# A change to a kernel

A Trainium2 kernel in raw Bass. Each change is traced through the code before it is run; then its result is given, and at the end why.

## The inputs

From the reference program:

~~~python
kernel_name = 'mk_conv_seq_d2_conv_nchw512_80eca2'
~~~

The reference program's inputs, by name, type and shape:

~~~text
x: float32 [8, 512, 32, 32]
L0_conv_Wq: float32 [512, 512]
L0_conv_bq: float32 [512]
L0_conv_Wk: float32 [512, 512]
L0_conv_bk: float32 [512]
L0_conv_Wv: float32 [512, 512]
L0_conv_bv: float32 [512]
L0_conv_Wo: float32 [512, 512]
L0_conv_bo: float32 [512]
L0_conv_gamma: float32 [512]
L0_conv_beta: float32 [512]
L1_conv_gamma: float32 [512]
L1_conv_beta: float32 [512]
L1_conv_w_qkv: float32 [1536, 512]
L1_conv_b_qkv: float32 [1536]
L1_conv_w_proj: float32 [512, 512]
L1_conv_b_proj: float32 [512]
~~~

## The kernel

This version passes the check below. Parts that the changes do not touch are left out, as marked.

~~~python
from contextlib import ExitStack
import numpy as np
import concourse.bass as bass
from concourse import mybir
F32 = mybir.dt.float32
F32R = mybir.dt.float32r
BF16 = mybir.dt.bfloat16
ALU = mybir.AluOpType
ACT = mybir.ActivationFunctionType
AX_X = mybir.AxisListType.X
B, C, N = 8, 512, 1024
P = 128
HEADS = 8
D = C // HEADS
CT = C // P
NT = N // P
HALF = 512
NH = N // HALF
GROUPS = 32
GC = C // GROUPS
EPS = 1e-5
XT_SLOTS = 4
SLOTS = 3
GRAN = 16
HI, LO = 0, 1
THREE = ((HI, HI), (HI, LO), (LO, HI))
class Arena:
    def __init__(self, tensor, size):
        self.tensor, self.size, self.at = tensor, size, 0
    def take(self, *shape):
        n = int(np.prod(shape))
        assert self.at + n <= self.size, (self.at, n, self.size)
        view = self.tensor[:, self.at:self.at + n]
        self.at += n
        if len(shape) > 1:
            names = "abcdef"[:len(shape)]
            view = view.rearrange(f"p ({' '.join(names)}) -> p {' '.join(names)}",
                                  **dict(zip(names[1:], shape[1:])))
        return view
def f(ap):
    return ap.bitcast(F32)
def build(nc, x, wq_t, wv_t, wk, wo_t, bq0, bv0, bk0, bo0, gamma0, beta0, gamma1, beta1, w1, bqkv1, bproj1, out):
    y_dram = nc.dram_tensor("y_dram", [B, C, N], F32).ap()
    xn_dram = nc.dram_tensor("xn_dram", [B, P, 2, CT, N], F32R).ap()
    w1_dram = nc.dram_tensor("w1_dram", [GRAN, P, 2, CT, P], F32R).ap()
# ... lines 46 to 48 left out
    def rows(w):
        return w.rearrange("(j p) m -> p j m", p=P)
    def column(v):
        return v.rearrange("(j p) -> p j", p=P)
    with ExitStack() as ctx:
        def sb(name, shape, dt):
            return ctx.enter_context(nc.sbuf_tensor(name, shape, dt))
        def sem(name):
            return ctx.enter_context(nc.semaphore(name))
        R_SIZE, A_SIZE = 265 * 128, 64 * 256
# ... lines 59 to 83 left out
        q_hl, k_hl = r1.take(2, 2, N), r1.take(2, 2, N)
        mx = r1.take(N)
        ones_r = r1.take(P)
        hid = r1.take(2, CT, N)
# ... lines 88 to 97 left out
        SMALL = 676
# ... lines 99 to 101 left out
        ones64 = s.take(D)
        max2 = s.take(2, NT, NH)
        max_cols = s.take(2, D)
        mean_var = s.take(CT, B, 2)
# ... lines 106 to 124 left out
        psum = [ctx.enter_context(nc.psum_tensor(f"psum{i}", [P, 2, HALF], F32)) for i in range(4)]
        def bank(i):
            return psum[i // 2][:, i % 2, :]
        w_loaded = [sem("w_loaded0"), sem("w_loaded1")]
        consts_loaded = sem("consts_loaded")
# ... lines 130 to 173 left out
        q_free = [sem("q_free0"), sem("q_free1")]
        k_copied = sem("k_copied")
        k_step = sem("k_step")
        v_first_full, v_first_done = sem("v_first_full"), sem("v_first_done")
        sums_full, sums_copied = sem("sums_full"), sem("sums_copied")
        sums_inverted = sem("sums_inverted")
        turn_full, turn_read = sem("turn_full"), sem("turn_read")
        next_norm_ready = sem("next_norm_ready")
        xn_made = sem("xn_made")
        xn_hi_done = sem("xn_hi_done")
        xn_lo_done = sem("xn_lo_done")
        xn_split = sem("xn_split")
        xn_stored = [sem("xn_stored0"), sem("xn_stored1")]
        xn_loaded = sem("xn_loaded")
        work_full = sem("work_full")
        work_free = sem("work_free")
        qk_hi_done = sem("qk_hi_done")
        max_ready = sem("max_ready")
        scores_full = sem("scores_full")
        probs_ready = sem("probs_ready")
        pv_done = sem("pv_done")
        sum_step = sem("sum_step")
        last_sums = sem("last_sums")
        o_ready = sem("o_ready")
        o_normed = sem("o_normed")
        hid_hi_done = sem("hid_hi_done")
        hid_lo_done = sem("hid_lo_done")
        res_loaded = sem("res_loaded")
        res_scaled = sem("res_scaled")
        out_stored = [sem("out_stored0"), sem("out_stored1")]
        block = ctx.enter_context(nc.Block())
        T0, U0, A0, RING0 = NT, NT + CT, NT + 2 * CT, NT + 3 * CT
        G_S, T_S, U_S, A_S, SPLITS = NT, NT + CT, NT + 2 * CT, NT + 3 * CT, NT + 4 * CT
        G0 = [min(g, CT - 2) * P for g in range(CT)]
        AHEAD = 3
        U_STEPS = 5
        def ring_bank(t):
            return bank(4 + t % 4)
        def k_bank(half):
            return psum[2 * half][:, 1 - half]
        def q_bank(half):
            return psum[3 - half][:, half]
        PAIRS = CT
        QK, MAXES = 2 * NH, NT * NH
        Q_OF, K_OF = 0, 1
        QK_ORDER = ((K_OF, 0), (K_OF, 1), (Q_OF, 0), (Q_OF, 1))
        K_STEPS, K_COPIES = 2, 3
        WORK0 = 2 * MAXES
        NEXT = 2 * MAXES
        WORK = PAIRS * NEXT + NT + CT * NH
        assert WORK % 2 == 0 and WORK0 % 2 == 0
        def qk_used(b, p):
            return (b * PAIRS + p + 2) * QK
        def proj_used(b, t, last):
            before = (PAIRS - 1) * NEXT if last else PAIRS * NEXT + NT
            return b * WORK + (WORK0 + before + t)
        FIRST_MADE = NH * CT
        STORED = CT // 2 * 2 * 16
        ONE = 1
        ADDS = 2 * (NT - 1)
        PIECES = 2 * CT
        NORMED0 = HID0 = ONE + NH
        def slot_row(i):
            return i - SLOTS if i >= SLOTS else NT - SLOTS + (i - NT) % SLOTS
        def proj_tiles(last):
            if last:
                return [(o, half) for half in range(NH) for o in range(CT)]
            return [(o, half) for o in range(CT) for half in range(NH)]
        SCALE = 1.0 / float(np.sqrt(D))
        LAST_SUMS = ONE + (B * PAIRS - 1) * ADDS
        class Tally:
            def __init__(self):
                self.base, self.n, self.started = 0, 0, False
            def start(self, b):
                self.base, self.n, self.started = b * WORK, WORK0, True
            def next(self):
                self.n += 1
                return self.base + self.n, bank(6 + self.n % 2)
            def next_pair(self):
                self.n += 2
                return self.base + self.n
            def upto(self, n=0):
                return self.base + self.n - n
        def mirror(part, i):
            n = CT - 1 - i
            of = bank(part)[:, 0:n * P].rearrange("p (g c) -> p g c", c=P)
            return gs[:, part, i + 1:CT, i * P:(i + 1) * P], of
        @block.sync
        def _(sp):
            for h in range(NH):
                sp.dma_start(x32[:, :, h * HALF:(h + 1) * HALF], x_v[0, :, :, h * HALF:(h + 1) * HALF]).then_inc(x_loaded[h], 16)
            weights = (wv_t, wq_t, wo_t, wk)
            for w in range(2):
                sp.dma_start(w32[:, w], rows(weights[w])).then_inc(w_loaded[w], 16)
            for i, (to, of) in enumerate((
                    (bias_rows[:, 0], bq0.rearrange("(a n) -> a n", a=1).to_broadcast([P, C])),
                    (bias_rows[:, 1], bv0.rearrange("(a n) -> a n", a=1).to_broadcast([P, C])))):
                sp.dma_start(to, of).then_inc(consts_loaded, 16)
            for to, of in ((bo_c, bo0), (bk_c, bk0), (g0_c, gamma0), (b0_c, beta0), (g1_c, gamma1), (b1_c, beta1),
                           (bp_c, bproj1), (bqkv_c, bqkv1)):
# ... lines 274 to 278 left out
            def store_y(b):
                for h in range(NH):
                    sp.wait_ge(y_ready, b * NH * CT + (h + 1) * CT)
                    sp.dma_start(y_v[b, :, :, h * HALF:(h + 1) * HALF], y32[:, h]).then_inc(y_stored[h], 16)
            def x_free(b):
                sp.wait_ge(x_lo_done, (b + 1) * CT)
                sp.wait_ge(ring_full, b * RING0 + NT)
# ... lines 286 to 297 left out
            def pieces(first, n):
                return f(w1_dram[first:first + n].rearrange("g p a j m -> p g (a j m)"))
            def load_stream(slot, first):
                sp.dma_start(f(w_s[:, slot].rearrange("p g a j m -> p g (a j m)")), pieces(first, 2)).then_inc(ws_loaded[slot], 16)
            def load_y(tb, first=False):
                if not first:
                    sp.wait_ge(xn_stored[1], (tb - 1) * STORED)
                sp.dma_start(y_row, y_v[tb, :, 0]).then_inc(y_loaded[0], 16)
# ... lines 306 to 311 left out
            for half in out_stored:
                sp.sem_inc(half, ONE)
            load_y(1, True)
            sp.wait_ge(qk_hi_done, QK)
            load_stream(1, 4)
            def batch1(b, last, stage):
                sp.wait_ge(qk_hi_done, qk_used(b, 0))
                load_stream(0, 6)
                sp.wait_ge(qk_hi_done, qk_used(b, 1))
                load_stream(1, 10 if last else 0)
                if stage:
                    load_y(b + 2)
                sp.wait_ge(qk_hi_done, qk_used(b, 2))
                load_stream(0, 8)
                if not last:
                    for half in xn_stored:
                        sp.wait_ge(half, (b + 1) * STORED)
                    sp.dma_start(f(xn), f(xn_dram[b + 1])).then_inc(xn_loaded, 16)
                    sp.wait_ge(qk_hi_done, qk_used(b, 3))
                    load_stream(1, 10)
                sp.wait_ge(pv_done, ONE + (b + 1) * PAIRS * NT)
                if last:
                    sp.wait_ge(sum_step, LAST_SUMS + NT - 1)
                    sp.wait_ge(last_sums, NT - 1)
                else:
                    sp.wait_ge(sum_step, ONE + (b + 1) * PAIRS * ADDS)
                sp.dma_start(res32, y_v[b]).then_inc(res_loaded, 16)
                for o in range(CT):
                    sp.wait_ge(work_free, proj_used(b, proj_tiles(last).index((o, NH - 1)) + 1, last))
                    sp.dma_start(out_v[b, :, o], res32[:, o]).then_inc(out_stored[o // 2], 16)
                    if not last and o % 2:
                        load_stream(o // 2, 2 + o // 2 * 2)
# ... lines 344 to 350 left out
        def _(pool):
# ... lines 352 to 359 left out
            mid = eye_wide[:, C - P:C]
            pool.affine_select(out=mid, in_=mid, compare_op=ALU.not_equal, fill=1.0, base=0,
                               pattern=[[-1, P]], channel_multiplier=1).then_inc(pool_step, 1)
            pool.wait_ge(pool_step, 8)
            pool.affine_select(out=eye, in_=eye, compare_op=ALU.not_equal, fill=1.0, base=0,
                               pattern=[[-1, P]], channel_multiplier=1).then_inc(pool_step, 1)
            for h in range(2):
                pool.wait_ge(pool_step, 9 + h)
                pool.affine_select(out=mask[D * h:D * h + 32, :, :], in_=mask[D * h:D * h + 32, :, :],
                                   compare_op=ALU.not_equal, fill=-1.0, base=0,
                                   pattern=[[-1, NT], [0, P]], channel_multiplier=1).then_inc(pool_step, 1)
            blocks = group_avg.rearrange("p (g c) -> p g c", c=GC)
            pool.wait_ge(pool_step, 11)
            pool.affine_select(out=blocks, in_=blocks, compare_op=ALU.is_ge, fill=0.0, base=0,
                               pattern=[[-GC, P // GC], [0, GC]], channel_multiplier=1).then_inc(pool_step, 1)
            pool.wait_ge(pool_step, 12)
            pool.affine_select(out=blocks, in_=blocks, compare_op=ALU.is_ge, fill=0.0, base=GC - 1,
                               pattern=[[GC, P // GC], [0, GC]], channel_multiplier=-1).then_inc(pool_step, 1)
            pool.wait_ge(pool_step, 13)
            pool.sem_inc(consts_ready, 1)
            with pool.Fori(0, GRAN) as g:
                pool.dma_start(gran32, w1[g]).then_inc(gran_loaded, 16)
# ... lines 382 to 387 left out
                pool.wait_ge(gran_stored, g * 16 + 16)
            pool.sem_inc(sum_step, ONE)
            pool.wait_ge(y_full, B * NH * CT)
            pool.memset(f(ones_r), 1.0).then_inc(pads_ready, 1)
            def split_rows(tb):
                pool.dma_start(p_sum, y_v[tb, :, 1:3]).then_inc(y_loaded[1], 16)
                for j in range(CT):
                    pool.wait_ge(xn_hi_done, FIRST_MADE + (tb - 1) * CT + j + 1)
                    pool.tensor_tensor(raw[j].bitcast(F32R), raw[j], f(hi_slot[:, j % 2]), ALU.subtract).then_inc(xn_split, 1)
                    pool.wait_ge(xn_split, (tb - 1) * CT + j + 1)
                    pool.dma_start(f(xn_dram[tb, :, HI, j]), f(hi_slot[:, j % 2])).then_inc(xn_stored[j % 2], 16)
                    pool.dma_start(f(xn_dram[tb, :, LO, j]), raw[j]).then_inc(xn_stored[j % 2], 16)
                    if j == 0:
                        pool.wait_ge(xn_stored[0], (tb - 1) * STORED + STORED // 2)
                        pool.dma_start(y_row, y_v[tb, :, 3]).then_inc(y_loaded[2], 16)
            pool.wait_ge(norm_ready, 1)
            split_rows(1)
            def batch1(b, last, stage):
                for half in xn_stored:
                    pool.wait_ge(half, (b if last else b + 1) * STORED)
                for p in range(PAIRS):
                    last_pair = last and p == PAIRS - 1
                    pairs = b * PAIRS + p
                    for i in range(1, NT):
                        for half in range(1 if last_pair else NH):
                            cols = slice(half * HALF, (half + 1) * HALF)
                            if i == 1 and half == 0:
                                pool.wait_ge(sums_full, ONE + pairs)
                            pool.wait_ge(probs_ready, ONE + pairs * 2 * NT + 2 * i + half + 1)
                            pool.wait_ge(sum_step, ONE + pairs * ADDS + (i - 1 if last_pair else 2 * (i - 1) + half))
                            pool.tensor_tensor(p_sum[:, :, cols], probs[:, 0, :, cols] if i == 1 else p_sum[:, :, cols],
                                               probs[:, i % SLOTS, :, cols], ALU.add).then_inc(sum_step, 1)
                if stage:
                    pool.wait_ge(sums_full, ONE + (b + 1) * PAIRS)
                    split_rows(b + 2)
# ... lines 423 to 427 left out
        def _(act):
            def hi(to, of):
                act.activation(to, of, ACT.Copy).then_inc(hi_done, 1)
            def w_hi(w):
                act.wait_ge(w_loaded[w % 2], 16 * (w // 2 + 1))
                act.activation((w_v, w_q, w_o, w_k)[w][:, HI], w32[:, w % 2], ACT.Copy).then_inc(w_hi_done, 1)
            def xt_hi(b, n, first=False):
                act.wait_ge(ring_full, b * RING0 + n + 1)
                if not first or n >= XT_SLOTS:
                    act.wait_ge(xt_used, b * NT + n - XT_SLOTS + 1)
                hi(xt[:, n % XT_SLOTS, HI], ring_bank(n))
            def batch(b, first, last):
                for n in range(0 if first else AHEAD, NT):
                    xt_hi(b, n, first)
                    if 3 <= n < 3 + CT:
                        if n == 3:
                            for h in range(NH):
                                act.wait_ge(x_loaded[h], b * 16 + 16)
                            if not first:
                                act.wait_ge(y_full, b * NH * CT)
                        act.activation(xs[:, HI, n - 3], x32[:, n - 3], ACT.Copy).then_inc(x_hi_done, 1)
                    if first and n in (3, 5):
                        w_hi(n // 2 - 1)
# ... lines 451 to 453 left out
                for i in range(2):
                    act.wait_ge(mirror_full, b * 4 + 2 * i + 1)
                    act.activation(*mirror(HI, i), ACT.Copy).then_inc(mirror_hi_done, 1)
                if first:
                    w_hi(2)
# ... lines 459 to 482 left out
            batch(B - 1, False, True)
            work = Tally()
            def norm_first(u):
                j, half = u % CT, u // CT
                cols = slice(half * HALF, (half + 1) * HALF)
                act.wait_ge(xn_made, u + 1)
                act.activation(xn[:, HI, j, cols], y_first[:, j, cols], ACT.Copy).then_inc(xn_hi_done, 1)
            def norm_row(tb, j, scale, bias):
                made = FIRST_MADE + (tb - 1) * CT + j + 1
                act.wait_ge(y_loaded[(0, 1, 1, 2)[j]], tb * 16)
                act.activation(raw[j], raw[j], ACT.Identity, scale=scale, bias=bias).then_inc(xn_made, 1)
                act.wait_ge(xn_made, made)
                if j >= 2:
                    act.wait_ge(xn_stored[j % 2], (tb - 1) * STORED + STORED // 2)
                act.activation(hi_slot[:, j % 2], raw[j], ACT.Copy).then_inc(xn_hi_done, 1)
            def q_hi(pair, par, i, made):
                half = QK_ORDER[i][1]
                act.wait_ge(q_full[half], made + 1)
                act.activation(q_hl[:, par, HI, half * HALF:(half + 1) * HALF], q_bank(half), ACT.Identity,
                               bias=bqkv_c[:, pair:pair + 1]).then_inc(qk_hi_done, 1)
            def k_copies(pair, i, made):
                half = QK_ORDER[i][1]
                ps = k_bank(half)
                act.wait_ge(k_full[half], made + 1)
                act.activation(k_hi[half], ps, ACT.Identity,
                               bias=bqkv_c[:, CT + pair:CT + pair + 1]).then_inc(qk_hi_done, 1)
                if half == 0:
                    if not isinstance(made, int):
                        act.wait_ge(k_free[1], made)
                    act.activation(k_raw[:, 0:P], ps[:, 0:P], ACT.Identity, scale=0.0, bias=nbk_c[:, pair:pair + 1])
                else:
                    act.wait_ge(k_free[0], made + 1)
                    act.wait_ge(k_copied, made * K_COPIES + 1)
                    act.activation(k_raw[:, 0:P], k_raw[:, HALF:HALF + P], ACT.Copy).then_inc(k_copied, 1)
                    act.wait_ge(k_copied, made * K_COPIES + 2)
                act.activation(k_raw[:, P:P + HALF], ps, ACT.Copy).then_inc(k_copied, 1)
            def qk_hi(pair, par, i, made):
                if QK_ORDER[i][0] == K_OF:
                    k_copies(pair, i, made)
                else:
                    q_hi(pair, par, i, made)
            def copy_sums(b, p):
                pairs = b * PAIRS + p
                act.wait_ge(o_normed, NORMED0 + pairs * NH)
                act.wait_ge(sums_full, ONE + pairs + 1)
                act.activation(recip, psum[1][:, :, :], ACT.Copy).then_inc(sums_copied, 1)
            def hid_hi(b, pair, h):
                cols = slice(h * HALF, (h + 1) * HALF)
                act.wait_ge(o_normed, NORMED0 + b * PAIRS * NH + pair * NH + h + 1)
                act.activation(hid[:, HI, pair, cols], o32s[:, pair % 2, cols], ACT.Identity,
                               bias=bqkv_c[:, 2 * CT + pair:2 * CT + pair + 1]).then_inc(hid_hi_done, 1)
            for i, (v, root) in enumerate(((bn_var, bn_scale), (gn_in, gn_tmp))):
                act.wait_ge(var_ready, i + 1)
                act.activation(root, v, ACT.Sqrt).then_inc(root_ready, 1)
            act.activation(unused, eye[:, 0:CT], ACT.Exp)
            act.sem_inc(probs_ready, ONE)
            act.sem_inc(o_ready, ONE)
            act.sem_inc(sums_copied, ONE)
            act.wait_ge(norm_ready, 1)
            for u in range(FIRST_MADE):
                norm_first(u)
            for i in range(QK):
                qk_hi(0, 0, i, 0)
            for i in range(NT):
                act.wait_ge(v_first_full, i + 1)
                act.activation(v_t[:, i], bank(i % CT), ACT.Copy).then_inc(v_first_done, 1)
                if i % 2:
                    norm_row(1, i // 2, xn_scale[:, i // 2, 1:2], xn_bias[:, i // 2, 1:2])
            def batch1(b, last, stage):
                work.start(b)
                for p in range(PAIRS):
                    more = p < PAIRS - 1 or not last
                    par, pairs = (p + 1) % 2, b * PAIRS + p
                    for i in range(QK):
                        if more:
                            qk_hi((p + 1) % PAIRS, par, i, pairs + 1)
                        if p and i == 2:
                            copy_sums(b, p - 1)
                        if p >= 2 and i == 2:
                            for h in range(NH):
                                hid_hi(b, p - 2, h)
                    for i in range(NT):
                        before = slot_row(i)
                        for half in range(NH):
                            cols = slice(half * HALF, (half + 1) * HALF)
                            act.wait_ge(scores_full, pairs * 2 * NT + 2 * i + half + 1)
                            if i < SLOTS and p == 0:
                                if i == 0 and half == 0:
                                    act.wait_ge(pv_done, ONE + pairs * NT)
                                    act.wait_ge(sum_step, ONE + pairs * ADDS)
                                if i < NH and half == 0:
                                    act.wait_ge(out_stored[i], ONE + b * CT // 2 * 16)
                                if i == SLOTS - 1 and half == 0:
                                    for stored in xn_stored:
                                        act.wait_ge(stored, (b if last else b + 1) * STORED)
                            elif i < SLOTS:
                                if half == 0:
                                    act.wait_ge(pv_done, ONE + (pairs - 1) * NT + before + 1)
                                act.wait_ge(sum_step, ONE + (pairs - 1) * ADDS + 2 * (before - 1) + half + 1)
                            else:
                                if half == 0:
                                    act.wait_ge(pv_done, ONE + pairs * NT + before + 1)
                                if more:
                                    act.wait_ge(sum_step, ONE + pairs * ADDS + 2 * (max(before, 1) - 1) + half + 1)
                                else:
                                    act.wait_ge((sum_step, last_sums)[half], (LAST_SUMS, 0)[half] + max(before, 1))
                            act.activation(probs[:, i % SLOTS, :, cols], psum[half][:, :, :], ACT.Exp,
                                           scale=SCALE).then_inc(probs_ready, 1)
                        if p and not more and i in (2, 3):
                            hid_hi(b, p - 1, i - 2)
                    if more:
                        for _ in range(MAXES):
                            work.next_pair()
                    act.wait_ge(hid_lo_done, ONE + pairs * NH)
                    act.wait_ge(pv_done, ONE + (pairs + 1) * NT)
                    act.activation(o32s[:, p % 2], psum[2][:, :, :].rearrange("p a n -> p (a n)"), ACT.Copy).then_inc(o_ready, 1)
                if not last:
                    for h in range(NH):
                        hid_hi(b, PAIRS - 2, h)
                def norm_rows(js):
                    for j in js:
                        norm_row(b + 2, j, next_norm[:, 0, j:j + 1], next_norm[:, 1, j:j + 1])
                if stage:
                    act.wait_ge(sum_step, ONE + (b * PAIRS + PAIRS - 1) * ADDS + 2 * (2 * SLOTS - 1))
                    act.wait_ge(next_norm_ready, 2 * b + 2)
                    norm_rows(range(1))
                if not last:
                    copy_sums(b, PAIRS - 1)
                for h in range(NH):
                    hid_hi(b, PAIRS - 1, h)
                act.wait_ge(res_loaded, (b + 1) * 16)
# ... lines 614 to 623 left out
        def _(dve):
            def split_w(w):
                to = (w_v, w_q, w_o, w_k)[w]
                dve.wait_ge(w_hi_done, w + 1)
                dve.tensor_tensor(to[:, LO], w32[:, w % 2], f(to[:, HI]), ALU.subtract).then_inc(w_lo_done, 1)
            dve.wait_ge(consts_ready, 1)
            FIRST, STEPS = 4, 2 * CT + 1
            def lo(to, of, hi_part):
                dve.tensor_tensor(to, of, f(hi_part), ALU.subtract).then_inc(lo_done, 1)
            def xt_lo(b, n):
                dve.wait_ge(hi_done, b * SPLITS + n + 1)
                to = xt[:, n % XT_SLOTS]
                lo(to[:, LO], ring_bank(n), to[:, HI])
            def batch_stats(b):
                for j in range(CT):
                    dve.bn_aggr(mean_var[:, j, b], stats[:, j, b * NH:(b + 1) * NH].rearrange("p a k -> p (a k)")).then_inc(stats_ready, 1)
            def batch(b, first, last):
                for n in range(0 if first else AHEAD, NT):
                    xt_lo(b, n)
                    j = n - 3
                    if 0 <= j < CT:
                        if j == 0:
                            dve.wait_ge(x_summed, b * (CT + 2))
                            for h in range(NH):
                                dve.wait_ge(x_loaded[h], b * 16 + 16)
                        dve.reduce_sum(s_col[:, j:j + 1], x32[:, j], AX_X).then_inc(x_summed, 1)
                        dve.wait_ge(x_hi_done, b * CT + j + 1)
                        dve.tensor_tensor(xs[:, LO, j], x32[:, j], f(xs[:, HI, j]), ALU.subtract).then_inc(x_lo_done, 1)
# ... lines 652 to 674 left out
                def t_lo(o):
                    dve.wait_ge(hi_done, b * SPLITS + T_S + o + 1)
                    lo(ts[:, LO, o], stage32[:, o % 2], ts[:, HI, o])
                for o in range(CT):
                    dve.wait_ge(ring_full, b * RING0 + T0 + o + 1)
                    if not first or o >= 2:
                        dve.wait_ge(lo_done, b * SPLITS + (T_S + o - 1 if o >= 2 else 0))
                    dve.scalar_tensor_tensor(out=stage32[:, o % 2], in0=bias_rows[:, 1], scalar=s_col[:, o:o + 1],
# ... lines 683 to 716 left out
                def a_lo(g):
                    dve.wait_ge(hi_done, b * SPLITS + A_S + g + 1)
                    lo(a_s[:, LO, g], stage32[:, g % 2], a_s[:, HI, g])
# ... lines 720 to 737 left out
                for h in range(NH):
                    for o in range(CT):
                        dve.wait_ge(y_ready, b * NH * CT + h * CT + o + 1)
                        if first or last:
                            to = stats[:, o, b * NH + h, :]
                        else:
# ... lines 744 to 753 left out
            def then(ins):
                nonlocal steps
                steps += 1
                ins.then_inc(dve_step, 1)
                dve.wait_ge(dve_step, steps)
            def invert(root, v, tmp):
                then(dve.reciprocal(root, root))
                then(dve.tensor_tensor(tmp, root, root, ALU.mult))
                then(dve.tensor_tensor(tmp, tmp, v, ALU.mult))
                then(dve.tensor_scalar(tmp, tmp, -0.5, 1.5, ALU.mult, ALU.add))
                then(dve.tensor_tensor(root, root, tmp, ALU.mult))
            def wide(v):
                return v.unsqueeze(2).to_broadcast([P, CT, B])
            dve.wait_ge(y_counted, B * NH * CT)
            for j in range(CT):
# ... lines 769 to 798 left out
            dve.tensor_tensor(xn_bias, xn_bias, wide(b1_c), ALU.add).then_inc(norm_ready, 1)
            work = Tally()
            def q_lo(pair, par, i, made):
                half = QK_ORDER[i][1]
                cols = slice(half * HALF, (half + 1) * HALF)
                dve.wait_ge(qk_hi_done, made * QK + i + 1)
                dve.scalar_tensor_tensor(out=q_hl[:, par, LO, cols], in0=q_bank(half), scalar=bqkv_c[:, pair:pair + 1],
                                         in1=f(q_hl[:, par, HI, cols]), op0=ALU.add,
                                         op1=ALU.subtract).then_inc(q_free[half], 1)
            def k_steps(par, i, made):
                half = QK_ORDER[i][1]
                ps, old = k_bank(half), k_raw[:, 0:HALF]
                cols = slice(half * HALF, (half + 1) * HALF)
                hi, lo = k_hl[:, par, HI, cols], k_hl[:, par, LO, cols]
                count = (made * NH + half) * K_STEPS
                dve.wait_ge(k_copied, made * K_COPIES + 1 + 2 * half)
                dve.tensor_tensor(hi, ps, old, ALU.subtract).then_inc(k_step, 1)
                dve.wait_ge(k_step, count + 1)
                dve.tensor_tensor(old, old, f(hi), ALU.add).then_inc(k_step, 1)
                dve.wait_ge(k_step, count + 2)
                dve.tensor_tensor(lo, ps, old, ALU.subtract).then_inc(k_free[half], 1)
            def qk_lo(pair, par, i, made):
                if QK_ORDER[i][0] == K_OF:
                    k_steps(par, i, made)
                else:
                    q_lo(pair, par, i, made)
            def max_tile(m):
                n = work.next_pair()
                half, tile = m // NT, m % NT
                dve.wait_ge(work_full, n)
                dve.reduce_max(max2[:, :, tile, half], psum[3][:, :, :], AX_X).then_inc(work_free, 2)
            def max_join():
                dve.wait_ge(work_free, work.upto())
                dve.reduce_max(max_cols[:, :, 0:NT], max2, AX_X).then_inc(max_ready, 1)
            def max_rows(pairs):
                dve.wait_ge(turn_full, pairs + 1)
                dve.wait_ge(scores_full, pairs * 2 * NT)
                dve.tensor_tensor(mx.rearrange("p (j t) -> p j t", j=NT), psum[0][:, 0, 0:P].unsqueeze(1).to_broadcast([P, NT, P]),
                                  mask[:, :, :], ALU.mult).then_inc(turn_read, 1)
            def v_tile(b, i):
                n, ps = work.next()
                dve.wait_ge(work_full, n)
                if i == 0:
                    dve.wait_ge(pv_done, ONE + b * PAIRS * NT)
                dve.tensor_copy(v_t[:, i], ps).then_inc(work_free, 1)
            def invert_sums(b, p, first, n):
                pairs = b * PAIRS + p
                if first == 0:
                    dve.wait_ge(sums_copied, ONE + pairs + 1)
                for piece in range(first, first + n):
                    part = recip[:, piece // CT, piece % CT * P:(piece % CT + 1) * P]
                    dve.reciprocal(part, part).then_inc(sums_inverted, 1)
            def invert_last(h):
                pairs = (B - 1) * PAIRS + PAIRS - 1
                if h == 0:
                    dve.wait_ge(sums_full, ONE + pairs + 1)
                    dve.wait_ge(o_normed, NORMED0 + pairs * NH)
                dve.reciprocal(recip[:, h], psum[1][:, h]).then_inc(sums_inverted, CT)
            def normalise(b, p, h):
                pairs = b * PAIRS + p
                cols = slice(h * HALF, (h + 1) * HALF)
                if h == 0:
                    dve.wait_ge(o_ready, ONE + pairs + 1)
                dve.wait_ge(sums_inverted, pairs * PIECES + (h + 1) * CT)
                o32 = o32s[:, p % 2, cols]
                dve.tensor_tensor(o32, o32, recip[:, h], ALU.mult).then_inc(o_normed, 1)
            def add_last(i, pairs):
                if i == 1:
                    dve.wait_ge(sums_full, ONE + pairs)
                dve.wait_ge(probs_ready, ONE + pairs * 2 * NT + 2 * i + 2)
                if i > 1:
                    dve.wait_ge(last_sums, i - 1)
                cols = slice(HALF, N)
                dve.tensor_tensor(p_sum[:, :, cols], probs[:, 0, :, cols] if i == 1 else p_sum[:, :, cols],
                                  probs[:, i % SLOTS, :, cols], ALU.add).then_inc(last_sums, 1)
            def hid_lo(b, pair, h):
                cols = slice(h * HALF, (h + 1) * HALF)
                dve.wait_ge(hid_hi_done, b * PAIRS * NH + pair * NH + h + 1)
                dve.scalar_tensor_tensor(out=hid[:, LO, pair, cols], in0=o32s[:, pair % 2, cols],
                                         scalar=bqkv_c[:, 2 * CT + pair:2 * CT + pair + 1],
                                         in1=f(hid[:, HI, pair, cols]), op0=ALU.add, op1=ALU.subtract).then_inc(hid_lo_done, 1)
            dve.sem_inc(hid_lo_done, HID0)
            dve.sem_inc(o_normed, NORMED0)
            dve.wait_ge(norm_ready, 1)
            dve.wait_ge(y_first_loaded, 16)
            for u in range(NH * CT + 1):
                if u < NH * CT:
                    j, cols = u % CT, slice(u // CT * HALF, (u // CT + 1) * HALF)
                    dve.tensor_scalar(y_first[:, j, cols], y_first[:, j, cols], xn_scale[:, j, 0:1], xn_bias[:, j, 0:1],
                                      ALU.mult, ALU.add).then_inc(xn_made, 1)
                if u:
                    j, cols = (u - 1) % CT, slice((u - 1) // CT * HALF, ((u - 1) // CT + 1) * HALF)
                    dve.wait_ge(xn_hi_done, u)
                    dve.tensor_tensor(xn[:, LO, j, cols], y_first[:, j, cols], f(xn[:, HI, j, cols]), ALU.subtract).then_inc(xn_lo_done, 1)
            for i in range(QK):
                qk_lo(0, 0, i, 0)
            for m in range(MAXES):
                max_tile(m)
            max_join()
            def batch1(b, last, stage):
                work.start(b)
                for p in range(PAIRS):
                    more = p < PAIRS - 1 or not last
                    par, pairs = (p + 1) % 2, b * PAIRS + p
                    def next_qk(i):
                        if more:
                            qk_lo((p + 1) % PAIRS, par, i, pairs + 1)
                    max_rows(pairs)
                    next_qk(0)
                    if p >= 2:
                        for h in range(NH):
                            normalise(b, p - 2, h)
                    next_qk(1)
                    next_qk(2)
                    if p >= 2:
                        for h in range(NH):
                            hid_lo(b, p - 2, h)
                    if p == 0 and stage:
                        dve.wait_ge(xn_hi_done, FIRST_MADE + (b + 1) * CT)
                        for i, of in enumerate((xn_scale, xn_bias)):
                            dve.tensor_copy(next_norm[:, i], of[:, :, bass.ds(b + 2, 1)].rearrange("p j a -> p (j a)")).then_inc(next_norm_ready, 1)
                    if more:
                        if p == 0:
                            dve.wait_ge(max_ready, pairs + 1)
                        for m in range(MAXES):
                            max_tile(m)
                            if m == 0:
                                next_qk(3)
                            if p and m % 2:
                                invert_sums(b, p - 1, m // 2, 1)
                        max_join()
                    else:
                        invert_sums(b, p - 1, 0, PIECES)
                        for h in range(NH):
                            normalise(b, p - 1, h)
                        for i in range(1, NT):
                            add_last(i, pairs)
                            if i in (4, 5):
                                hid_lo(b, p - 1, i - 4)
                if last:
                    for h in range(NH):
                        invert_last(h)
                        normalise(b, PAIRS - 1, h)
                        hid_lo(b, PAIRS - 1, h)
                else:
                    for h in range(NH):
                        normalise(b, PAIRS - 2, h)
                    for i in range(NT):
                        v_tile(b + 1, i)
# ... lines 948 to 957 left out
                for t, (o, half) in enumerate(proj_tiles(last)):
                    n, ps = work.next()
                    cols = slice(half * HALF, (half + 1) * HALF)
                    dve.wait_ge(work_full, n)
                    dve.wait_ge(res_scaled, b * CT + o + 1)
                    dve.tensor_tensor(res32[:, o, cols], ps, res32[:, o, cols], ALU.add).then_inc(work_free, 1)
            with nc.Fori(0, B - 2, engines=[dve.engine], hint_back_edge=True) as b:
                batch1(b, False, True)
# ... lines 966 to 968 left out
        def _(pe):
            def product(to, pairs):
                for i, (w, m) in enumerate(pairs):
                    last = pe.matmul(to, w, m, start=(i == 0), stop=(i == len(pairs) - 1))
                return last
            def transpose_x(b, n, first=False):
                if n % (NT // NH) == 0:
                    pe.wait_ge(x_loaded[n // (NT // NH)], b * 16 + 16)
                if n >= 4 or not first:
                    pe.wait_ge(lo_done, b * SPLITS + n - 3)
                for j in range(CT):
                    last = pe.transpose(ring_bank(n)[:, j * P:(j + 1) * P], x32[:, j, n * P:(n + 1) * P], eye)
                last.then_inc(ring_full, 1)
            def four_tiles(to, split0, bank_free, stationary, moving, done):
                def step(o, j):
                    for i, (w, m) in enumerate(THREE):
                        last = pe.matmul(to(o), stationary(w, j, o), moving(m, j), start=(j == 0 and i == 0),
                                         stop=(j == CT - 1 and i == 2))
                    return last
                for j in range(2):
                    pe.wait_ge(lo_done, split0 + j + 1)
# ... lines 990 to 997 left out
            def batch(b, first, last_batch):
# ... lines 999 to 1014 left out
                for n in range(NT):
# ... lines 1016 to 1018 left out
                    if n == NT - 1:
                        pe.sem_inc(xt_used, 1)
                if first:
                    pe.wait_ge(w_lo_done, 1)
                def transpose_g(part, i):
                    to = mirror(part, i)[1]
                    for k in range(i + 1, CT):
                        last = pe.transpose(to[:, k - i - 1], f(gs[:, part, i, k * P:(k + 1) * P]), eye)
                    return last
                def t_product(o, j):
                    for i, (w, m) in enumerate(THREE):
                        last = pe.matmul(ring_bank(T0 + o), gs[:, w, j, o * P:(o + 1) * P], w_v[:, m, j],
                                         start=(j == 0 and i == 0), stop=(j == CT - 1 and i == 2))
                    return last
                pe.wait_ge(lo_done, b * SPLITS + G_S + 1)
                transpose_g(HI, 0).then_inc(mirror_full, 1)
# ... lines 1035 to 1090 left out
                def c_read(o):
                    if o == 3:
                        pe.wait_ge(c_ready, b + 1)
# ... lines 1094 to 1107 left out
            for i, of in enumerate((x1_mean, gn_in)):
                pe.wait_ge(gn_moved, i + 1)
                pe.matmul(bank(6 + i)[:, 0:CT * B], group_avg, of.rearrange("p j b -> p (j b)"),
                          start=True, stop=True).then_inc(gn_averaged, 1)
            work = Tally()
            def next_tile():
                n, ps = work.next()
                if work.started or work.n > 2:
                    pe.wait_ge(work_free, n - 2)
                return ps
            def qk_tile(slot, i, before=lambda j: None):
                of, half = QK_ORDER[i]
                cols = slice(half * HALF, (half + 1) * HALF)
                to = (q_bank, k_bank)[of](half)
                for j in range(CT):
                    before(j)
                    for k, (w, m) in enumerate(THREE):
                        last = pe.matmul(to, w_s[:, slot, of, w, j], xn[:, m, j, cols], start=(j == 0 and k == 0),
                                         stop=(j == CT - 1 and k == 2))
                last.then_inc((q_full, k_full)[of][half], 1)
            def max_tile(par, m):
                half, tile = m // NT, m % NT
                n = work.next_pair()
                if work.started or m:
                    pe.wait_ge(work_free, n - 2)
                for h in range(2):
                    rows_ = slice(h * D, (h + 1) * D)
                    last = pe.matmul(psum[3][:, h], q_hl[rows_, par, HI, tile * P:(tile + 1) * P],
                                     k_hi[half][rows_, :], start=True, stop=True)
                last.then_inc(work_full, 2)
            def max_turn(pairs):
                pe.wait_ge(max_ready, pairs + 1)
                pe.transpose(psum[0][:, 0, 0:P], max_cols.rearrange("p h t -> p (h t)"), eye).then_inc(turn_full, 1)
            def v_tile(i):
                product(next_tile(), [(xn[:, m, j, i * P:(i + 1) * P], w_v1[:, :, w, j])
                                      for j in range(CT) for w, m in THREE]).then_inc(work_full, 1)
            def scores(pairs, par, i, more):
                keys = slice(i * P, (i + 1) * P)
                for half in range(NH):
                    cols = slice(half * HALF, (half + 1) * HALF)
                    pe.wait_ge(probs_ready, ONE + pairs * 2 * NT + (2 * (i - 1) + half + 1 if i else 0))
                    if i == 0 and half == 0:
                        pe.wait_ge(turn_read, pairs + 1)
                        if more:
                            pe.wait_ge(k_free[0], pairs + 2)
                    if i == 0 and half == 1:
                        pe.wait_ge(sums_copied, ONE + pairs)
                    terms = [(k_hl[:, par, k, keys], q_hl[:, par, q, cols]) for k, q in ((HI, HI), (LO, HI), (HI, LO))]
                    if i == 0:
                        terms.append((ones_r, mx[:, cols]))
                    for t, (k, q) in enumerate(terms):
                        for h in range(2):
                            rows_ = slice(h * D, (h + 1) * D)
                            last = pe.matmul(psum[half][:, h], k[rows_], q[rows_], start=(i == 0 and t == 0),
                                             stop=(t == len(terms) - 1), skip_group_check=(i > 0))
                    last.then_inc(scores_full, 1)
            def weigh(b, p, i, more):
                pairs = b * PAIRS + p
                for half in range(NH):
                    pe.wait_ge(probs_ready, ONE + pairs * 2 * NT + 2 * i + half + 1)
                    if i == 0 and half == 0:
                        pe.wait_ge(o_ready, ONE + pairs)
                        if more:
                            pe.wait_ge(k_free[1], pairs + 2)
                            pe.wait_ge(q_free[1], pairs + 2)
                    for h in range(2):
                        head = slice((2 * p + h) * D, (2 * p + h + 1) * D)
                        last = pe.matmul(psum[2][h * D:(h + 1) * D, half], v_t[:, i, head],
                                         probs[:, i % SLOTS, h, half * HALF:(half + 1) * HALF], start=(i == 0), stop=(i == NT - 1))
                last.then_inc(pv_done, 1)
            def sums(pairs, last=False):
                pe.wait_ge(probs_ready, ONE + (pairs + 1) * 2 * NT)
                if last:
                    pe.wait_ge(sum_step, LAST_SUMS + NT - 1)
                    pe.wait_ge(last_sums, NT - 1)
                else:
                    pe.wait_ge(sum_step, ONE + (pairs + 1) * ADDS)
                for half in range(NH):
                    for h in range(2):
                        last = pe.matmul(psum[1][h * D:(h + 1) * D, half], ones64, p_sum[:, h, half * HALF:(half + 1) * HALF],
                                         start=True, stop=True)
                last.then_inc(sums_full, 1)
# ... lines 1190 to 1217 left out
            def batch1(b, last):
                work.start(b)
                loads = b * ((PAIRS + 2) // 2)
                for p in range(PAIRS):
                    more = p < PAIRS - 1 or not last
                    par, pairs = p % 2, b * PAIRS + p
                    def next_qk(i):
                        if more:
                            if i == 0:
                                slot = p % 2
                                pe.wait_ge(ws_loaded[slot], (loads + p // 2 + 1 + slot) * 16)
                                if p == PAIRS - 1:
                                    pe.wait_ge(xn_loaded, (b + 1) * 16)
                            if i == 1:
                                pe.wait_ge(o_ready, ONE + pairs)
                            if i == 2:
                                pe.wait_ge(work_free, work.upto())
                            qk_tile(p % 2, i)
                    made = [0]
                    def next_max():
                        m = made[0]
                        made[0] += 1
                        if more:
                            if m == 0:
                                pe.wait_ge(qk_hi_done, (pairs + 2) * QK - 1)
                                pe.wait_ge(q_free[0], pairs + 2)
                            if m == 1:
                                pe.wait_ge(qk_hi_done, (pairs + 2) * QK)
                            max_tile(1 - par, m)
# ... lines 1247 to 1272 left out
                for t, (o, half) in enumerate(proj_tiles(last)):
# ... lines 1274 to 1280 left out
                    product(next_tile(), [(w_s[:, slot, piece, w, j], hid[:, m, j, cols])
                                          for j in range(CT) for w, m in THREE]).then_inc(work_full, 1)
            with nc.Fori(0, B - 1, engines=[pe.engine], hint_back_edge=True) as b:
                batch1(b, False)
            batch1(B - 1, True)
def kernel(**inputs):
# ... lines 1287 to 1306 left out
    for name, v in host.items():
        v = _np.ascontiguousarray(v)
        arrays[name] = v
        args.append(nc.dram_tensor(name, v.shape, _mybir.dt.from_np(v.dtype), kind="ExternalInput").ap())
    args.append(nc.dram_tensor("out", (B, C, N), F32, kind="ExternalOutput").ap())
# ... lines 1312 to 1315 left out
~~~

## The check

Each version is built for the chip and then run in the instruction-level simulator with its race detector on. The run must end, and the outputs must be finite and agree with the reference within bounds. A version can fail by a data race, a semaphore race, a deadlock, NaN or inf, wrong values, a read of memory that it has not written, or a refusal by the build. The simulator fills memory that was never written with NaN and refuses most reads of bytes that still belong to an earlier tile.

## Change 1, to the kernel above

~~~diff
--- before.py
+++ after.py
@@ -189,6 +189,7 @@
         work_free = sem("work_free")
         qk_hi_done = sem("qk_hi_done")
         max_ready = sem("max_ready")
+        max_reduced = sem("max_reduced")
         scores_full = sem("scores_full")
         probs_ready = sem("probs_ready")
         pv_done = sem("pv_done")
@@ -215,6 +216,7 @@
             return psum[3 - half][:, half]
         PAIRS = CT
         QK, MAXES = 2 * NH, NT * NH
+        COPIED = tuple(range(3, MAXES - 2, 2))
         Q_OF, K_OF = 0, 1
         QK_ORDER = ((K_OF, 0), (K_OF, 1), (Q_OF, 0), (Q_OF, 1))
         K_STEPS, K_COPIES = 2, 3
@@ -252,6 +254,10 @@
             def next_pair(self):
                 self.n += 2
                 return self.base + self.n
+            def pair(self, m):
+                return self.base + self.n + 2 * (m + 1)
+            def skip(self, pairs):
+                self.n += 2 * pairs
             def upto(self, n=0):
                 return self.base + self.n - n
         def mirror(part, i):
@@ -526,6 +532,10 @@
                 act.wait_ge(o_normed, NORMED0 + pairs * NH)
                 act.wait_ge(sums_full, ONE + pairs + 1)
                 act.activation(recip, psum[1][:, :, :], ACT.Copy).then_inc(sums_copied, 1)
+            def copy_max(pairs, m):
+                act.wait_ge(work_full, work.pair(m))
+                act.wait_ge(max_reduced, ONE + pairs * len(COPIED) + COPIED.index(m))
+                act.activation(mx.rearrange("p (h n) -> p h n", h=2), psum[3][:, :, :], ACT.Copy).then_inc(work_free, 2)
             def hid_hi(b, pair, h):
                 cols = slice(h * HALF, (h + 1) * HALF)
                 act.wait_ge(o_normed, NORMED0 + b * PAIRS * NH + pair * NH + h + 1)
@@ -563,6 +573,8 @@
                                 hid_hi(b, p - 2, h)
                     for i in range(NT):
                         before = slot_row(i)
+                        if more and 2 * i - 1 in COPIED:
+                            copy_max(pairs, 2 * i - 1)
                         for half in range(NH):
                             cols = slice(half * HALF, (half + 1) * HALF)
                             act.wait_ge(scores_full, pairs * 2 * NT + 2 * i + half + 1)
@@ -591,8 +603,7 @@
                         if p and not more and i in (2, 3):
                             hid_hi(b, p - 1, i - 2)
                     if more:
-                        for _ in range(MAXES):
-                            work.next_pair()
+                        work.skip(MAXES)
                     act.wait_ge(hid_lo_done, ONE + pairs * NH)
                     act.wait_ge(pv_done, ONE + (pairs + 1) * NT)
                     act.activation(o32s[:, p % 2], psum[2][:, :, :].rearrange("p a n -> p (a n)"), ACT.Copy).then_inc(o_ready, 1)
@@ -823,12 +834,17 @@
                 else:
                     q_lo(pair, par, i, made)
             def max_tile(m):
-                n = work.next_pair()
                 half, tile = m // NT, m % NT
-                dve.wait_ge(work_full, n)
+                dve.wait_ge(work_full, work.pair(m))
                 dve.reduce_max(max2[:, :, tile, half], psum[3][:, :, :], AX_X).then_inc(work_free, 2)
-            def max_join():
+            def copied_max(m):
+                half, tile = m // NT, m % NT
+                dve.wait_ge(work_free, work.pair(m))
+                dve.reduce_max(max2[:, :, tile, half], f(mx).rearrange("p (h n) -> p h n", h=2), AX_X).then_inc(max_reduced, 1)
+            def max_join(copied):
+                work.skip(MAXES)
                 dve.wait_ge(work_free, work.upto())
+                dve.wait_ge(max_reduced, copied)
                 dve.reduce_max(max_cols[:, :, 0:NT], max2, AX_X).then_inc(max_ready, 1)
             def max_rows(pairs):
                 dve.wait_ge(turn_full, pairs + 1)
@@ -878,6 +894,7 @@
                                          scalar=bqkv_c[:, 2 * CT + pair:2 * CT + pair + 1],
                                          in1=f(hid[:, HI, pair, cols]), op0=ALU.add, op1=ALU.subtract).then_inc(hid_lo_done, 1)
             dve.sem_inc(hid_lo_done, HID0)
+            dve.sem_inc(max_reduced, ONE)
             dve.sem_inc(o_normed, NORMED0)
             dve.wait_ge(norm_ready, 1)
             dve.wait_ge(y_first_loaded, 16)
@@ -894,7 +911,7 @@
                 qk_lo(0, 0, i, 0)
             for m in range(MAXES):
                 max_tile(m)
-            max_join()
+            max_join(ONE)
             def batch1(b, last, stage):
                 work.start(b)
                 for p in range(PAIRS):
@@ -921,12 +938,16 @@
                         if p == 0:
                             dve.wait_ge(max_ready, pairs + 1)
                         for m in range(MAXES):
+                            if m in COPIED:
+                                continue
                             max_tile(m)
                             if m == 0:
                                 next_qk(3)
-                            if p and m % 2:
+                            if m - 1 in COPIED:
+                                copied_max(m - 1)
+                            if p and (m == 1 or m and m % 2 == 0):
                                 invert_sums(b, p - 1, m // 2, 1)
-                        max_join()
+                        max_join(ONE + (pairs + 1) * len(COPIED))
                     else:
                         invert_sums(b, p - 1, 0, PIECES)
                         for h in range(NH):
~~~

### Trace

1. The hunks, in order.
- A new semaphore `max_reduced`.
- `COPIED = range(3, 14, 2)`, with MAXES = 16: 3, 5, 7, 9, 11, 13, six tiles.
- `Tally.pair` and `Tally.skip`.
- ACT `copy_max`: reads `psum[3]` (banks 6 and 7), writes `mx`, adds 2 to `work_free`.
- ACT calls it at the head of key trip i for m = 2i-1, and `work.skip` replaces sixteen `next_pair` calls.
- DVE `max_tile` uses `work.pair(m)`; `copied_max` reads `mx`, writes a `max2` column and adds 1 to `max_reduced`; `max_join` skips and waits on both semaphores.
- `sem_inc(max_reduced, ONE)`, a `max_join(ONE)` call, and the DVE loop with `continue`, `copied_max` and a new `invert_sums` condition.

2. Counter arithmetic. PE still calls `next_pair` per tile. In the prologue DVE has n = 0, so `pair(0)` = 2 and `pair(15)` = 32; `skip(16)` gives 32 and the join waits for 32. At b = 0, n = 32: p = 0 gives `pair(3)` = 40, against PE's 32 + 4·2 = 40. After four pairs n = 160, as before, so the DVE `v_tile` numbers are unchanged. ACT starts from the same base, skips once per pair, and calls `copy_max` before the skip. All three tallies agree.

3. Which tiles have a consumer? ACT takes i = 2..7, that is m = 3..13. DVE takes 0, 1, 2, 4, 6, 8, 10, 12, 14, 15. Together that is 16, each adding 2 to `work_free`. `copied_max(m - 1)` runs for m = 4, 6, ..., 14, six times. Every `max2` column is written. With `more` false (last batch, p = 3), neither the ACT call nor the DVE loop runs.

4. Can `work_free`, now raised by two engines, satisfy a wait wrongly? PE's `max_tile` waits for `n - 2`, and n - 2 counts every earlier tile. Tile 4 is therefore not computed until ACT's copy of 3 completes, and tile 5 not until DVE's reduce of 4 completes. The chain is full(3), ACT +2, PE, full(4), DVE +2, so no two increments are concurrent. In `copied_max(3)` DVE waits for `pair(3)`, but `max_tile(4)` has already waited for `pair(4)` in `work_full`, which PE raises only after the ACT increment. No semaphore race appears here.

5. Bank use. Do ACT's read and DVE's read of `psum[3]` overlap, or PE's write with either? The PSUM page of the Trainium skill says any two of these engines on one bank and quadrant at once raise a collision, reads against reads included. The alternation in step 4 separates them: DVE's reduce of 4 begins after full(4), which comes after the copy of 3 completed. `q_bank(0)` is also `psum[3][:, 0]`; PE writes it at `next_qk(2)` after `wait_ge(work_free, work.upto())`, which covers ACT's increments. Its `q_lo` reader finishes before tile 0 through `q_free[0]`, and the ACT reader through `qk_hi_done`. The banks are kept apart.

6. Is `mx` still needed when ACT overwrites it? `max_rows` writes it and PE reads it as `(ones_r, mx[:, cols])` only at i == 0, for both halves. The first copy is at i = 2. In trip i = 1 ACT waited for `scores_full` of pairs·16 + 3 and then + 4, past both i = 0 increments (1 and 2). The Trainium skill's TensorE page states that matmuls complete in program order, so those reads are over. DVE's write of `mx` precedes them by `turn_read`. The overwrite is ordered.

7. Copy against copied reduction. For m = 5 ACT waits for `max_reduced` of 1 + 6·pairs + 1, which is `copied_max(3)` finished. For m = 13 it is 1 + 6·pairs + 5, five reductions finished. For m = 3 it is 1 + 6·pairs, met at pair 0 by the initial ONE and later by all six of the previous pair. DVE reads `mx` after `work_free` reaches `pair(m)`, so the ACT write has landed. Only DVE increments `max_reduced`, on its own in-order queue. After the last copy, `max_join` waits for 1 + 6·(pairs + 1); `max_ready`, PE's transpose and `turn_full` then lead to the next `max_rows`. Both directions of the hazard close.

8. `max2` before the join. The join waits for `work_free` to pass all sixteen tiles and for the six reductions, so same-engine read-after-write has completion semaphores. Overwriting `max2` in the next pair follows `max_ready`, either directly at p == 0 or through `turn_full` in `max_rows`.

9. Values and operands. `mx` is taken beside `ones_r` from `r1` and read through `f`, so it appears to be an F32R view; ACT's Copy may round. The maxima serve only as a shift for each query, applied to all keys of its row, and the sums come from the same shifted probabilities, so small rounding cancels. They already came from the HI parts alone. The shape [P, 1024] splits as 2 × 512, matching `psum[3]`, and the reduction gives [P, 2] for `max2[:, :, tile, half]`. PSUM to SBUF on ACT is legal, and `copied_max` has one SBUF input. One semaphore more is small growth.

10. Are all eight pieces of `recip` inverted? m = 1 gives 0; 2 gives 1; 4, 6, 8, 10, 12, 14 give 2, 3, 4, 5, 6, 7. None is in `COPIED`, m = 0 is falsy, and 15 is odd. The first still has the `sums_copied` wait. All eight, once, in order.

11. Can the engines wait in a circle? PE's interleaving of `next_max` is in lines left out (1247 to 1272). From printed lines: ACT does all four `qk_hi` before its first exponential, so the qk tiles precede the key trips. At trip i = 2 ACT needs tile 3, which needs DVE's tile 2 and nothing of ACT's trip 2. DVE at tile 4 needs ACT past exponentials 0 and 1. At i = 5, ACT needs tile 9 after exponential 4, which waits for `weigh(1)`, since `slot_row(4)` = 1. PE waits at tile 10 for that copy. With about two tiles per trip, scores 4 and weigh 1 are already issued, and tile 9 does not need probs 5. `copied_max(3)` comes after tile 4 and before DVE turns to tile 6, while PE can make tile 5 without it; ACT's copy of 5 then proceeds. No circle comes from the printed lines; the hidden order is a remaining risk.

12. Forecast. The riskiest new access is ACT's write into `mx` at m = 3 while PE may hold it as a matmul operand. It is closed by `act.wait_ge(scores_full, pairs * 2 * NT + 2 * i + half + 1)` of trip i = 1. The shared `work_free` is closed by PE's `n - 2` wait. No certain fault was found; the residual doubt is PE's unseen interleaving. The version is expected to pass.

Verdict before the run: it passes the check (chance of passing: 88 in 100).

### Result

The version passed the check. It also gave the right result on a Trainium2 chip.

## Why change 1 passed

A near version failed with a data race:

~~~text
PsumBankConflict: PSUM bank conflict (core 0): PE WRITE(psum3) and the earlier Activation READ(psum3) both use PSUM bank 6, partitions 0-31, and nothing orders them: the earlier instruction is Activation instruction #356 and engine PE is only synchronized with Activation instructions through #355.
Prior Instruction I-1746 : ACT Activation wait:S[max_reduced]>=R[Activation_tmp_1743] out=[dt.float32r@r_all_set+24576:[[33920, 128], [1, 1024]]] in=[dt.float32@psum3_set:[[1024, 128], [1, 1024]], 0, 1, 0] func=ActivationFunctionType.Copy  update:S[max_copied]++1
[cut]
~~~

From that version to this one:

~~~diff
--- before.py
+++ after.py
@@ -190,5 +190,5 @@
         qk_hi_done = sem("qk_hi_done")
         max_ready = sem("max_ready")
-        max_copied, max_reduced = sem("max_copied"), sem("max_reduced")
+        max_reduced = sem("max_reduced")
         scores_full = sem("scores_full")
         probs_ready = sem("probs_ready")
@@ -536,6 +536,5 @@
                 act.wait_ge(work_full, work.pair(m))
                 act.wait_ge(max_reduced, ONE + pairs * len(COPIED) + COPIED.index(m))
-                act.activation(mx.rearrange("p (h n) -> p h n", h=2), psum[3][:, :, :], ACT.Copy).then_inc(max_copied, 1)
-                act.sem_inc(work_free, 2)
+                act.activation(mx.rearrange("p (h n) -> p h n", h=2), psum[3][:, :, :], ACT.Copy).then_inc(work_free, 2)
             def hid_hi(b, pair, h):
                 cols = slice(h * HALF, (h + 1) * HALF)
@@ -839,7 +838,7 @@
                 dve.wait_ge(work_full, work.pair(m))
                 dve.reduce_max(max2[:, :, tile, half], psum[3][:, :, :], AX_X).then_inc(work_free, 2)
-            def copied_max(pairs, m):
+            def copied_max(m):
                 half, tile = m // NT, m % NT
-                dve.wait_ge(max_copied, pairs * len(COPIED) + COPIED.index(m) + 1)
+                dve.wait_ge(work_free, work.pair(m))
                 dve.reduce_max(max2[:, :, tile, half], f(mx).rearrange("p (h n) -> p h n", h=2), AX_X).then_inc(max_reduced, 1)
             def max_join(copied):
@@ -946,5 +945,5 @@
                                 next_qk(3)
                             if m - 1 in COPIED:
-                                copied_max(pairs, m - 1)
+                                copied_max(m - 1)
                             if p and (m == 1 or m and m % 2 == 0):
                                 invert_sums(b, p - 1, m // 2, 1)
~~~

The weakest place is handing `psum[3]`, banks 6 and 7, from ACT's copy back to PE. `copy_max` ends in `act.activation(..., ACT.Copy).then_inc(work_free, 2)`, and PE's `max_tile` does `pe.wait_ge(work_free, n - 2)` before its matmul. For m = 4 that value counts tiles 0 to 3, so PE writes only after the copy of tile 3 has completed.

The near version attached `max_copied` to the activation and raised `work_free` with a separate `act.sem_inc(work_free, 2)`. The PSUM page of the Trainium skill states the deciding rule: an increment on an engine instruction fires at its completion, while a sequencer instruction waits only for earlier ones to be dispatched. The message fits: PE's write to bank 6 is synchronized with Activation through #355, and the copy that reads `psum3`, I-1746 and likely #356, is left out. The writing PE instruction is cut off; it is likely the next `max_tile`. In that version only DVE waited on `max_copied`; its own `mx` read was ordered.

Now one completion increment serves both PE and DVE, whose `copied_max` waits for `work.pair(m)`. The near version on a chip: not run. The PSUM page says such a collision raises an error and mostly spoils reads.

The trace in hindsight. The forecast was right. Step 4 decided it: tile 4 waits "until ACT's copy of 3 completes", and step 5 applied that to the banks. It leaned on the increment being attached to the activation without saying so; that is the very point on which the near version differs. Step 12 ranked the `mx` write as riskiest, while the near version broke at the `psum[3]` read. Recounted: six copied and ten direct tiles, waits of 40 for tile 3 at the first pair, slots 0 to 7 of `recip` all hold. Step 11 rested on PE's left-out interleaving; the pass settles that doubt, and the chip result agrees.

To carry over. When a PSUM read moves to another engine, check that the increment which frees the bank for PE proves that read complete, as one attached to the reading instruction itself does, and is not a separate semaphore instruction issued after it with no wait or drain between.
